# A change to a kernel

A Trainium2 kernel in raw Bass. Each change is traced through the code before it is run; then its result is given, and at the end why.

## The inputs

From the reference program:

~~~python
kernel_name = 'mk_vit_tower_cls_d4_tok_img1024_r4_e944b1'
~~~

The reference program's inputs, by name, type and shape:

~~~text
x: float32 [8, 256, 256, 1]
cls_tok: float32 [1, 1, 256]
L0_tok_Wa: float32 [1024, 1]
L0_tok_ba: float32 [1]
L0_tok_Wd1: float32 [3072, 3]
L0_tok_bd1: float32 [3]
L0_tok_Wd2: float32 [12288, 3]
L0_tok_bd2: float32 [3]
L0_tok_Wd3: float32 [49152, 3]
L0_tok_bd3: float32 [3]
L0_attn_Wk: float32 [64, 256]
L0_attn_Wv: float32 [64, 256]
L0_attn_Wq: float32 [64, 256]
L0_attn_Wg: float32 [1, 256]
L0_attn_bg: float32 [1]
L0_attn_Wo: float32 [256, 64]
L0_ffn_norm_scale: float32 [256]
L0_ffn_w_router: float32 [8, 256]
L0_ffn_w_up: float32 [8, 1024, 256]
L0_ffn_w_down: float32 [8, 256, 512]
L1_attn_Wq_down: float32 [256, 1024]
L1_attn_Wk_down: float32 [256, 1024]
L1_attn_Wv_down: float32 [256, 1024]
L1_attn_Wq_up_c: float32 [64, 8]
L1_attn_Wq_up_e: float32 [64, 8]
L1_attn_Wk_up_c: float32 [64, 8]
L1_attn_Wk_up_e: float32 [64, 8]
L1_attn_Wv_up: float32 [64, 16]
L1_attn_Wc: float32 [256, 256]
L1_ffn_w_router: float32 [16, 256]
L1_ffn_gate_up_proj: float32 [16, 256, 1024]
L1_ffn_down_proj: float32 [16, 512, 256]
L1_ffn_w_gate: float32 [512, 256]
L1_ffn_w_up: float32 [512, 256]
L1_ffn_w_down: float32 [256, 512]
L2_attn_Win_f: float32 [1024, 256]
L2_attn_convw_f: float32 [512, 4]
L2_attn_convb_f: float32 [512]
L2_attn_Wx_f: float32 [80, 512]
L2_attn_Wdt_f: float32 [512, 16]
L2_attn_bdt_f: float32 [512]
L2_attn_Alog_f: float32 [512, 32]
L2_attn_Dp_f: float32 [512]
L2_attn_Wout_f: float32 [256, 512]
L2_attn_ln_g_f: float32 [256]
L2_attn_ln_b_f: float32 [256]
L2_attn_Win_b: float32 [1024, 256]
L2_attn_convw_b: float32 [512, 4]
L2_attn_convb_b: float32 [512]
L2_attn_Wx_b: float32 [80, 512]
L2_attn_Wdt_b: float32 [512, 16]
L2_attn_bdt_b: float32 [512]
L2_attn_Alog_b: float32 [512, 32]
L2_attn_Dp_b: float32 [512]
L2_attn_Wout_b: float32 [256, 512]
L2_attn_ln_g_b: float32 [256]
L2_attn_ln_b_b: float32 [256]
L2_attn_Wfuse: float32 [256, 512]
L2_attn_bfuse: float32 [256]
L2_ffn_gate_w: float32 [8, 256]
L2_ffn_down_w: float32 [8, 64, 256]
L2_ffn_down_b: float32 [8, 64]
L2_ffn_up_w: float32 [8, 256, 64]
L2_ffn_up_b: float32 [8, 256]
L3_attn_W_Q: float32 [256, 256]
L3_attn_W_K: float32 [256, 256]
L3_attn_W_V: float32 [256, 256]
L3_attn_W_K_prime: float32 [256, 256]
L3_attn_W_O: float32 [256, 256]
L3_attn_alpha: float32 []
L3_ffn_router_w: float32 [32, 256]
L3_ffn_router_b: float32 [32]
L3_ffn_weights1: float32 [32, 256, 64]
L3_ffn_bias1: float32 [32, 64]
L3_ffn_weights2: float32 [32, 64, 256]
L3_ffn_bias2: float32 [32, 256]
~~~

## The kernel

This version passes the check below. Parts that the changes do not touch are left out, as marked.

~~~python
from contextlib import ExitStack
import numpy as np
import concourse.bass as bass
from concourse import mybir
F32 = mybir.dt.float32
BF16 = mybir.dt.bfloat16
U32 = mybir.dt.uint32
ALU = mybir.AluOpType
ACT = mybir.ActivationFunctionType
AX = mybir.AxisListType.X
P = 128
B = 8
D = 256
C = D // P
IMG = 256
T = IMG + 1
TP = 3 * P
BANK = 512
# ... lines 19 to 24 left out
def signal(nc, ctx, name):
    return ctx.enter_context(nc.semaphore(name))
class Link:
    def __init__(self, eng, sem):
        self.eng, self.sem, self.i, self.per, self.k, self.done = eng, sem, None, 0, 0, 0
    def __call__(self, ins):
        ins.then_inc(self.sem, 1)
        self.k += 1
        at = self.done + self.k
        self.eng.wait_ge(self.sem, at if self.i is None else self.i * self.per + at)
    def enter(self, i, per):
        self.done, self.k, self.i, self.per = self.done + self.k, 0, i, per
    def leave(self, rounds):
        assert self.k == self.per, (self.k, self.per)
# ... lines 39 to 50 stand in the diff
    with nc.Block() as block:
        @block.sync
        def _(sp):
            sp.dma_start(k.cls[:], cls_tok).then_inc(k.loads, 16)
            sp.wait_ge(k.loads, 16)
        @block.vector
        def _(dve):
            nc.vector.memset(k.ones[:], 1.0)
            nc.vector.memset(k.mean[:], 1.0 / D)
            nc.vector.memset(k.eps[:, 0:1], 1e-5)
            nc.vector.memset(k.eps[:, 1:2], 1e-6)
            nc.vector.memset(k.xb[:], 0.0)
            nc.vector.memset(k.ident[:], 0.0).then_inc(k.const_set, 1)
        @block.gpsimd
        def _(pool):
            pool.wait_ge(k.const_set, 1)
            nc.gpsimd.affine_select(out=k.ident[:], in_=k.ident[:], compare_op=ALU.not_equal, fill=1.0,
                                    base=0, pattern=[[-1, P]], channel_multiplier=1).then_inc(k.const_set, 1)
            pool.wait_ge(k.const_set, 2)
def section_tokens(nc, k, img, wa, wd, tok_b):
    rows = [IMG >> l for l in range(4)]
# ... lines 72 to 77 stand in the diff
        lo = sb("lo", [P, BB, cols[1], rows[0]])
# ... lines 79 to 91 left out
        sums = ctx.enter_context(nc.psum_tensor("tok_sums", [P, BANK], F32))
        back = nc.dram_tensor("tok_back", [B, D, IMG], F32).ap()
# ... lines 94 to 100 stand in the diff
                sp.dma_start(pix[:], img).then_inc(img_in, 16)
                for g in range(4):
                    for l in (1, 2, 3):
                        sp.dma_start(w[l][G * g:G * g + G], wd[l]).then_inc(w_in, 16)
                    sp.dma_start(wca[G * g:G * g + G], wa).then_inc(w_in, 16)
                sp.dma_start(bias[:], tok_b.partition_broadcast(P)).then_inc(w_in, 16)
                for bb in range(BB):
                    sp.wait_ge(rec_done, bb + 1)
                    sp.dma_start(back_out[bb], pix[:, bb].rearrange("p r n -> p (r n)")).then_inc(out_done, 16)
                sp.wait_ge(out_done, 16 * BB)
                for c in range(C):
                    sp.dma_start(k.h[:, c, :, 1:T], back_in[c]).then_inc(tok_in, 16)
                sp.wait_ge(tok_in, 16 * C)
            @block.tensor
            def _(pe):
                pe.wait_ge(dots, 1)
                nc.tensor.matmul(sums[:, 0:20], group[:], part[:], start=True, stop=True).then_inc(summed, 1)
            @block.scalar
            def _(act):
                act.wait_ge(logits, 1)
                nc.scalar.activation(ex[:], lg[:], ACT.Exp).then_inc(exped, 1)
            @block.vector
            def _(dve):
# ... lines 124 to 150 left out
                for j, l in enumerate((3, 2, 1)):
                    n = 3 * cols[l] * rows[l]
                    for bb in range(BB):
                        for s in range(3):
                            at = j * 6 + bb * 3 + s
# ... lines 156 to 181 left out
                for bb in range(BB):
                    nc.vector.tensor_scalar_mul(low[3][:, bb], low[3][:, bb], ex[:, 18 + bb:19 + bb])
                    for j, l in enumerate((3, 2, 1)):
                        for s in range(3):
                            at = j * 6 + bb * 3 + s
                            last = nc.vector.tensor_scalar_mul(det[l][:, bb, s], det[l][:, bb, s], ex[:, at:at + 1])
                link(last)
                for l in (3, 2, 1):
# ... lines 190 to 199 left out
                    for bb in range(BB):
                        L, Hh = lo[:, bb, 0:R, 0:2 * N], hi[:, bb, 0:R, 0:2 * N]
                        nc.vector.tensor_tensor(dst[:, bb, 0::2, :], L, Hh, ALU.add)
                        last = nc.vector.tensor_tensor(dst[:, bb, 1::2, :], L, Hh, ALU.subtract)
                        if l == 1:
                            last.then_inc(rec_done, 1)
# ... lines 206 to 230 stand in the diff
            if use and i >= 2:
# ... lines 232 to 234 left out
            use(B - 1)
# ... lines 236 to 267 stand in the diff
            if use:
                dve.wait_ge(k.ln_free, i + 2)
                use(i)
    return tensor, scalar, vector
def section_memory(nc, k, wqv, wk, wg, bg, wo):
    M = 64
# ... lines 274 to 279 stand in the diff
        w_qv, w_k = sb("wqv", [P, C, 2 * M]), sb("wk", [P, C, M])
        w_g, w_gd = sb("wg", [P, C]), sb("wgd", [P, C, B * B])
        w_o, nbg = sb("wo", [M, D]), sb("nbg", [P, 1])
# ... lines 283 to 289 left out
        p_s, p_r = ps("ps", [P, BANK]), ps("pr", [P, BANK])
# ... lines 291 to 303 stand in the diff
                    pool.wait_ge(s["decays"], i + 1)
                    for t in range(2):
                        part = dec[:, i % 2, t * T:t * T + P]
                        ins = nc.gpsimd.affine_select(out=part, in_=part, compare_op=ALU.is_ge, fill=0.0, base=0,
                                                      pattern=[[1, P]], channel_multiplier=-1)
                    ins.then_inc(s["masked"], 1)
            @block.tensor
            def _(pe):
# ... lines 312 to 332 left out
                def spread(i):
# ... lines 334 to 341 left out
                    nc.tensor.matmul(p_c[:, 0:T], pick[:, i, :], cum[:], start=True, stop=True).then_inc(s["spread"], 1)
# ... lines 343 to 382 left out
            def _(act):
# ... lines 384 to 419 left out
            def _(dve):
# ... lines 421 to 451 left out
                for i in range(B):
                    weigh(i)
                    if i:
                        add(i - 1)
# ... lines 456 to 462 stand in the diff
def attention_slots(A, fold):
# ... lines 464 to 466 left out
    if fold:
# ... lines 468 to 470 left out
    for u in range(-2, U + 2):
# ... lines 472 to 496 left out
        if 0 <= u + 1 < U:
            use("m", u + 1)
# ... lines 499 to 509 stand in the diff
        wq, wk = sb("wq", [P, QS, C, G * P]), sb("wk", [P, A, C, G * P])
# ... lines 511 to 527 left out
        rp = sb("rp", [P, 3, T]) if rope else None
# ... lines 529 to 531 left out
        ring = ps("ring", [P, RING, 2, BANK])
# ... lines 533 to 541 stand in the diff
        def read_out(eng, *key):
            eng.wait_ge(free[order[key] % RING], order[key] // RING + 1)
        def bank(*key):
            return ring[:, order[key] % RING]
        def released(ins, *key):
            ins.then_inc(free[order[key] % RING], 1)
# ... lines 548 to 553 left out
        with nc.Block() as block:
            @block.sync
            def _(sp):
                ld = lambda dst, src: sp.dma_start(dst, src).then_inc(s["w_in"], 16)
                if fold:
                    for j in range(3):
                        ld(fd[:, j], fold[j])
                    ld(fu[:], fold[3])
                else:
                    ld(wq[:, 0], w_q)
                    ld(wk[:, 0], w_k)
                    ld(wv[:], w_v)
                    if A == 2:
                        ld(wk[:, 1], w_k2)
                ld(wo[:], w_o)
                ld(cst[:], con["cst"][:, 0:2])
                ld(maskf[:], con["mask"])
                ld(ind[:], con["ind"])
                if rope:
# ... lines 573 to 578 stand in the diff
                    pool.wait_ge(k.ln_free, i + 2)
                    if i >= 2:
                        read_out(pool, "v", i - 2)
                    nc.gpsimd.tensor_copy(xl[:, i % 2], k.x[:, :, i, T - 1:T].broadcast_to([P, C, HEADS])).then_inc(s["xl_in"], 1)
# ... lines 583 to 613 left out
            def _(pe):
# ... lines 615 to 661 left out
                def scores(u, a, jp):
# ... lines 663 to 677 left out
                    for t in range(2):
                        for o in range(2):
                            if row:
                                j = 2 * jp + o
                                r = slice(32 * j, 32 * j + 32)
                                at, w = (t * P, (t + 1) * P) if causal else (t * 256, 256)
                                ins1 = nc.tensor.matmul(dst1[:, o, at:at + w], q[r, b1, t * P:t * P + P], kk[r, b1, a, 0:w], start=not causal, stop=not causal or t == 1)
                        for o in range(2):
                            if col:
                                j = 2 * (1 - jp) + o
                                r = slice(32 * j, 32 * j + 32)
                                at, q0 = (t * 256, t * P) if causal else (t * 256, 0)
# ... lines 690 to 716 left out
                def values(u, a):
# ... lines 718 to 879 left out
            def _(dve):
# ... lines 881 to 993 left out
                for u in range(-2, U + 2):
# ... lines 995 to 1013 left out
                    if u >= G and g == 1:
                        take_last_spread(i - 1)
# ... lines 1016 to 1030 stand in the diff
        w_in, w_x = sb("win", [P, C, 2 * DI]), sb("wx", [P, DJ, 2 * NS_ + RK])
# ... lines 1032 to 1053 left out
        py = ps("py", [P, 2, BANK])
        pm = k.ln_ps
# ... lines 1056 to 1063 stand in the diff
            return u - B * d
        def one_state(n):
            return eyeb[:, n:n + 1].broadcast_to([3 * NS_, P])
        def units(eng, body):
# ... lines 1068 to 1077 left out
        def per_unit(eng, sem, u, per):
            n = [0]
            def link(ins):
                n[0] += 1
                assert n[0] <= per
                ins.then_inc(sem, 1)
                eng.wait_ge(sem, u * per + n[0])
            return link
        with nc.Block() as block:
            @block.sync
            def _(sp):
                f, b = dirs
                first = ((w_in[:], f["win"]), (cols[:, 0], f["cols"]), (w_x[:], f["wx"]), (w_dt[2 * NS_:], f["wdt"]), (a_n[:, 0], f["alog"]),
                         (a_n[:, 1], b["alog"]), (cols[:, 1], b["cols"]), (w_out[:, 0], f["wout"]), (w_out[:, 1], b["wout"]), (w_fu[:], f["wfu"]), (lnc[:, 0, 0:2], f["ln"]),
# ... lines 1092 to 1097 stand in the diff
                for dst, src in ((w_in[:], b["win"]), (w_x[:], b["wx"]), (w_dt[2 * NS_:], b["wdt"])):
                    sp.dma_start(dst, src).then_inc(s["in_back"], 16)
                sp.wait_ge(s["f_done"], B)
                sp.dma_start(w_fu[:], b["wfu"]).then_inc(s["out_back"], 16)
            @block.gpsimd
            def _(pool):
                pool.wait_ge(k.ln_free, B + 1)
                pool.sem_inc(s["hc_done"], 4)
# ... lines 1106 to 1139 left out
                    def link(ins, w):
                        n[0] += w
                        ins.then_inc(s["soft_link"], w)
                        pool.wait_ge(s["soft_link"], u * 3 * DJ + n[0])
# ... lines 1144 to 1163 left out
                def body(u, v, d, before, after):
                    scanned, summed, c_free = Turn(u, SUB, 4), Turn(u, NCH, 2), Turn(u, NS_, 2)
# ... lines 1166 to 1216 left out
            def _(pe):
# ... lines 1218 to 1273 left out
                def variance(u):
                    pe.wait_ge(s["sqd"], u + 1)
                    for c in range(C):
                        ins = nc.tensor.matmul(pm[:, 1, 0:T], k.mean[:], k.ln_sq[:, c, :], start=(c == 0), stop=(c == C - 1))
                    ins.then_inc(s["var"], 1)
# ... lines 1279 to 1370 left out
            def _(act):
# ... lines 1372 to 1423 left out
                def square(u):
                    act.wait_ge(s["o_out"], u + 1)
                    nc.scalar.activation(k.ln_sq[:], k.ln_cen[:], ACT.Square).then_inc(s["sqd"], 1)
                def root(u):
                    act.wait_ge(s["var"], u + 1)
                    per_unit(act, s["act_tail"], u, 1)(nc.scalar.activation(k.ln_rstd[:], pm[:, 1, 0:T], ACT.Ln, bias=k.eps[:, 0:1]))
                    nc.scalar.activation(pm[:, 1, 0:T], k.ln_rstd[:], ACT.Exp, scale=-0.5).then_inc(s["std"], 1)
# ... lines 1431 to 1451 left out
                def body(u, v, d, before, after):
                    for n in range(NCH):
# ... lines 1454 to 1463 left out
                        for m in range(4):
                            free = Turn(u, SUB, 4)(4 * (n - 1) + m + 1) if n or before is not None else None
# ... lines 1466 to 1527 left out
            def _(dve):
# ... lines 1529 to 1553 left out
                def scale(u):
# ... lines 1555 to 1602 left out
                out_chunk(last, 1, 1, DJ - 1)
# ... lines 1604 to 1613 stand in the diff
        wg, wd, wu = sb("wg", [P, C, E]), sb("wd", [P, C, E * BN]), sb("wu", [P, HC, D])
        bd, bu = sb("bd", [P, HC]), sb("bu", [P, C, E])
        iota = sb("iota", [P, E])
# ... lines 1617 to 1624 left out
        hid = sb("hid", [P, 2, HC, T])
# ... lines 1626 to 1638 stand in the diff
                    if i:
                        pe.wait_ge(s["h_act"], 2 * i + half - 1)
# ... lines 1641 to 1644 left out
                    ins.then_inc(s["h_done"], 1)
                def up(i):
                    pe.wait_ge(s["h_scaled"], i + 1)
# ... lines 1648 to 1662 left out
                nc.tensor.matmul(pl[:, 0:B * E], k.ones[0:B, 0:P], diag[:].rearrange("p b e -> p (b e)"), start=True, stop=True).then_inc(s["spread"], 1)
# ... lines 1664 to 1669 left out
            def _(act):
                ln_scalar(act)
                act.wait_ge(s["sm_in"], 1)
                nc.scalar.activation(ex[:], lg[:], ACT.Exp).then_inc(s["sm_out"], 1)
                act.wait_ge(s["w_in"], 16 * 6)
                for i in range(B):
                    for j in range(HC):
                        if j % 2 == 0:
                            act.wait_ge(s["h_done"], 2 * i + j // 2 + 1)
                        if i >= 2 and j == 0:
                            act.wait_ge(s["y_done"], i - 1)
                        ins = nc.scalar.activation(hid[:, i % 2, j, :], ph[:, j // 2, j % 2, 0:T], ACT.Gelu, bias=bd[:, j:j + 1])
                        if j % 2:
                            ins.then_inc(s["h_act"], 1)
            @block.vector
            def _(dve):
# ... lines 1686 to 1690 left out
                def scale(i):
                    dve.wait_ge(s["h_act"], 2 * i + 2)
                    g = gcol[:, i, :].unsqueeze(2).broadcast_to([P, HC, T])
                    nc.vector.tensor_tensor(hid[:, i % 2], hid[:, i % 2], g, ALU.mult).then_inc(s["h_scaled"], 1)
# ... lines 1695 to 1701 left out
                nc.vector.tensor_scalar_mul(pool_[:], pool_[:], 1.0 / T).then_inc(s["pooled"], 1)
                dve.wait_ge(s["logits"], 1)
                link(nc.vector.tensor_reduce(st[:, 0:1], pl[0:B, 0:E], AX, ALU.max))
                nc.vector.tensor_scalar(lg[:], pl[0:B, 0:E], st[:, 0:1], None, ALU.subtract).then_inc(s["sm_in"], 1)
# ... lines 1706 to 1721 left out
                nc.vector.tensor_tensor(diag[:], wt[:].unsqueeze(1).broadcast_to([B, B, E]), k.ident[0:B, 0:B].unsqueeze(2).broadcast_to([B, B, E]), ALU.mult).then_inc(s["diag_set"], 1)
# ... lines 1723 to 1728 left out
                for c in range(C):
                    ins = nc.vector.tensor_tensor(bprod[:, c], gates, bu[:, c, :].unsqueeze(1).broadcast_to([P, B, E]), ALU.mult)
                link(ins)
                link(nc.vector.tensor_reduce(bias[:], bprod[:], AX, ALU.add))
                for i in range(B):
                    scale(i)
# ... lines 1735 to 1741 stand in the diff
    return min(P, NTOK - m * P)
NTOK = B * T
# ... lines 1744 to 1750 stand in the diff
    NBLK = (K * NTOK + E * (P - 1)) // P
    HID = 512
    J = HID // P
# ... lines 1754 to 1759 stand in the diff
        w_r, rb, sc = sb("wr", [P, C, E]), sb("rb", [P, E]), sb("sc", [P, C])
        iota = sb("iota", [P, 48])
        iorev, k128 = sb("iorev", [P, E]), sb("k128", [P, NCK])
        tri_f, tri = sb("trif", [P, P]), sb("tri", [P, P], BF16)
        oneb = sb("oneb", [P, P], BF16)
        zero, valid = sb("zero", [P, D]), sb("valid", [P, NCK])
# ... lines 1766 to 1776 left out
        rw = sb("rw", [P, C, E + P])
        tok = sb("tok", [P, NCK, 2 * E + D])
        rstd = sb("rstd", [P, 2, 1 + rms, T])
        if rms:
            xn, eps2 = sb("xn", [P, 2, C, T]), sb("eps2", [P, 1])
# ... lines 1782 to 1790 left out
        pu = ps("pu", [P, 2, 2, BANK])
# ... lines 1792 to 1795 left out
# ... lines 1796 to 1809 stand in the diff
        xf, hf = flat(k.x[:]), flat(k.h[:])
        per_chunk = lambda ap: ap.unsqueeze(2).broadcast_to([P, NCK, E])
        per_expert = lambda ap: ap.unsqueeze(1).broadcast_to([P, NCK, E])
# ... lines 1813 to 1820 left out
        with nc.Block() as block:
            @block.sync
            def _(sp):
                sp.dma_start(w_r[:], w_router).then_inc(s["r_in"], 16)
                sp.dma_start(iota[:], k.iota.partition_broadcast(P)).then_inc(s["r_in"], 16)
                sp.dma_start(tri_f[:], k.tri).then_inc(s["r_in"], 16)
                if rms:
                    sp.dma_start(sc[:], scale).then_inc(s["r_in"], 16)
                if top == "one":
                    sp.dma_start(rb[:], b_router.partition_broadcast(P)).then_inc(s["r_in"], 16)
                if shared:
                    sp.dma_start(up[:, WR - 1], w_up[E]).then_inc(s["s_in"], 16)
# ... lines 1833 to 1838 stand in the diff
                        sp.wait_ge(s["y_ps"], b - WR + 1)
                    if shared and b == WR - 1:
                        sp.wait_ge(s["sh_out"], B)
                    e = sp.value_load(eb[0:1, b:b + 1], min_val=0, max_val=E - 1)
                    if glu:
                        sp.dma_start(up[:, v], w_up[bass.ds(e, 1)].rearrange("o p c f -> p (o c) f")).then_inc(wsem[v], 16)
                        sp.dma_start(down[:, v], w_down[bass.ds(e, 1)].rearrange("o p c f -> p (o c) f")).then_inc(wsem[v], 16)
                    else:
                        sp.dma_start(wt[:, v], w_up[bass.ds(e, 1)].rearrange("o p f -> p (o f)")).then_inc(wsem[v], 16)
# ... lines 1848 to 1852 left out
                ahead = WR - 1
# ... lines 1854 to 1862 left out
            def _(pool):
                if rms:
                    for i in range(B):
                        pool.wait_ge(s["xn_set"], i + 1)
                        nc.gpsimd.tensor_tensor(k.h[:, :, i, :], k.h[:, :, i, :], xn[:, i % 2], ALU.add).then_inc(s["skipped"], 1)
                pool.wait_ge(s["zeroed"], 16)
                pool.wait_ge(s["routed"], 1)
                for m in range(NCK):
                    w = chunk_width(m)
                    pool.wait_ge(s["tok_set"], m + 1)
                    for j in range(K):
                        nc.gpsimd.indirect_dma_start(x_dram, bass.IndirectOffsetOnAxis(ap=slot[0:w, j, m:m + 1], axis=0), tok[0:w, m, rows], None).then_inc(scattered, 16)
                for v in range(YR):
                    pool.wait_ge(ysem[v], 16 * len(range(v, NBLK, YR)))
                for m in range(NCK):
                    w = chunk_width(m)
                    if m >= GR:
                        pool.wait_ge(s["mixed"], m - GR + 1)
                    for j in range(K):
                        nc.gpsimd.indirect_dma_start(yg[0:w, m % GR, j, :], None, y_dram, bass.IndirectOffsetOnAxis(ap=slot[0:w, j, m:m + 1], axis=0)).then_inc(gsem[m % GR], 16)
            @block.tensor
            def _(pe):
                def mean(i):
# ... lines 1886 to 1892 stand in the diff
                    if i >= 2:
                        pe.wait_ge(s["log"], i - 1)
                    for c in range(C):
                        ins = nc.tensor.matmul(pu[:, i % 2, 1, 0:T], k.mean[:], sq[i % 2][:, c, :], start=(c == 0), stop=(c == C - 1))
                    ins.then_inc(s["var"], 1)
                def turn_and_route(i):
                    if i == 0:
                        pe.wait_ge(s["rw_set"], 1)
                    for m in chunks_of[i]:
                        w = chunk_width(m)
                        at = slice(m * P, m * P + w)
# ... lines 1904 to 2009 left out
                for m in range(NCK):
# ... lines 2011 to 2017 left out
                    if m >= 2:
                        pe.wait_ge(s["combined"], m - 1)
# ... lines 2020 to 2025 stand in the diff
                def square(i):
# ... lines 2027 to 2042 stand in the diff
                        act.wait_ge(s["turned"], m + 1)
                        nc.scalar.copy(tok[0:w, m, :], pl[0:w, m % 2, 0:2 * E + D]).then_inc(s["tok_out"], 1)
                square(0)
# ... lines 2046 to 2087 left out
                def take_result(b):
# ... lines 2089 to 2091 left out
                    nc.scalar.activation(yo[:, b % YR, :], pl[:, 1, 0:D], ACT.Copy if glu else ACT.Relu).then_inc(s["y_in"], 1)
                    act.wait_ge(s["y_in"], b + 1)
                    act.dma_start(y_dram[b * P:b * P + P], yo[:, b % YR, :]).then_inc(ysem[b % YR], 16)
                if glu:
                    take_rows(0)
                for b in range(NBLK + 1):
                    if b < NBLK:
                        activate(b)
                    if glu and b + 1 < NBLK:
# ... lines 2101 to 2106 stand in the diff
                nc.vector.memset(zero[:], 0.0).then_inc(s["zero_set"], 1)
                nc.vector.memset(keep[:], 1.0)
                nc.vector.memset(oneb[:], 1.0)
                nc.vector.memset(valid[:], 1.0)
                link(nc.vector.memset(lg[:, NCK - 1, :], 0.0))
                nc.vector.memset(keep[:, :, 0:1], 0.0)
# ... lines 2113 to 2137 stand in the diff
                        dve.wait_ge(s["xn_set"], i + 1)
                        for c in range(C):
                            ins = nc.vector.scalar_tensor_tensor(out=xb[:, c], in0=xb[:, c], scalar=sc[:, c:c + 1], in1=rstd[:, i % 2, 1], op0=ALU.mult, op1=ALU.mult)
                    else:
# ... lines 2142 to 2149 stand in the diff
                wl = chunk_width(NCK - 1)
                for part in ((slice(0, P), slice(0, NCK - 1)), (slice(0, wl), slice(NCK - 1, NCK))):
# ... lines 2152 to 2243 left out
                for m in range(NCK):
# ... lines 2245 to 2254 left out
                        dve.wait_ge(s["mixed"], m + 1)
# ... lines 2256 to 2273 stand in the diff
        k.cls = sb("cls", [P, C])
        k.ones = sb("ones", [P, TP])
        k.mean = sb("mean", [P, P])
        k.ident = sb("ident", [P, P])
# ... lines 2278 to 2280 left out
        k.ln_ps = ctx.enter_context(nc.psum_tensor("ln_ps", [P, 2, BANK], F32))
        k.iota, k.tri, k.ctx = a["iota"], a["tri"], ctx
        section_constants(nc, k, a["cls"])
        section_tokens(nc, k, a["img"], a["wa"], [None, a["wd3"], a["wd2"], a["wd1"]], a["tok_b"])
# ... lines 2285 to 2300 stand in the diff
            section_attention(nc, k, "duo", False, 1.0 / DH ** 0.5, con, a["duo_q"], a["duo_k"], a["duo_v"], a["duo_o"],
                              w_k2=a["duo_k2"], alpha=a["duo_alpha"])
        if last >= 8:
            section_sparse(nc, k, "sw", 32, "one", a["sw_wr"], a["sw_w"], None, b_router=a["sw_br"])
        with nc.Block() as block:
            @block.sync
# ... lines 2307 to 2312 stand in the diff
def kmajors(w):
    E, K, M = w.shape
    return np.ascontiguousarray(w.reshape(E, K // P, P, M).transpose(0, 2, 1, 3))
def pad_rows(w):
    M = w.shape[1]
# ... lines 2318 to 2423 left out
~~~

## The check

Each version is built for the chip and then run in the instruction-level simulator with its race detector on. The run must end, and the outputs must be finite and agree with the reference within bounds. A version can fail by a data race, a semaphore race, a deadlock, NaN or inf, wrong values, a read of memory that it has not written, or a refusal by the build. The simulator fills memory that was never written with NaN and refuses most reads of bytes that still belong to an earlier tile.

## Change 1, to the kernel above

~~~diff
--- before.py
+++ after.py
@@ -39,12 +39,18 @@
         self.done, self.k, self.i = self.done + rounds * self.per, 0, None
 def settle(eng, k):
     eng.sem_inc(k.passed, 1)
-def clear(nc, k, sems):
-    with nc.Block() as block:
-        @block.vector
-        def _(dve):
-            for sem in [*sems, *k.shared]:
-                dve.sem_clear(sem)
+SHARED = ("dve_link", "act_link", "pool_link", "ln_free", "ln_mean", "ln_var", "ln_sqd", "ln_cent", "ln_std", "ln_log", "ffn_out")
+def open_section(nc, k, name):
+    k.sems = ExitStack()
+    k.dve_link, k.act_link, k.pool_link, k.ln_free, k.ln_mean, k.ln_var, k.ln_sqd, k.ln_cent, k.ln_std, k.ln_log, k.ffn_out = k.shared = [
+        signal(nc, k.sems, name + "_" + n) for n in SHARED]
+def close_section(k, sems):
+    if k.old is not None:
+        k.old.close()
+    k.old, k.stale = k.sems, [*sems, *k.shared]
+def clear_stale(eng, k):
+    for sem in k.stale:
+        eng.sem_clear(sem)
 class Kit:
     pass
 def section_constants(nc, k, cls_tok):
@@ -72,6 +78,7 @@
     cols = [8 >> l for l in range(4)]
     BB = 2
     G = 32
+    open_section(nc, k, "tokens")
     with ExitStack() as ctx:
         sb = lambda name, shape: ctx.enter_context(nc.sbuf_tensor("tok_" + name, shape, F32))
         pix = sb("pix", [P, BB, cols[0], rows[0]])
@@ -94,7 +101,7 @@
         back_out = back.rearrange("(s b) (q r) n -> s (b q) (r n)", s=BB, r=cols[0])
         back_in = back.rearrange("b (c f) n -> c f b n", c=C)
         sigs = img_in, w_in, dots, summed, logits, exped, rec_done, out_done, tok_in = tuple(
-            signal(nc, ctx, "tok_" + n) for n in ("img_in", "w_in", "dots", "summed", "logits", "exped", "rec_done", "out_done", "tok_in"))
+            signal(nc, k.sems, "tok_" + n) for n in ("img_in", "w_in", "dots", "summed", "logits", "exped", "rec_done", "out_done", "tok_in"))
         with nc.Block() as block:
             @block.sync
             def _(sp):
@@ -206,25 +213,25 @@
                     if l > 1:
                         link(last)
                         link(nc.vector.tensor_scalar_mul(dst[:], dst[:], 0.5))
-        clear(nc, k, sigs)
-def layer_norm(nc, k, block, after=None):
+        close_section(k, sigs)
+def layer_norm(nc, k, block, first=0):
     sq, rstd, ps = [k.ln_sq, k.ln_cen], k.ln_rstd, k.ln_ps
     def tensor(pe, use=None):
         def mean(i):
-            if i:
-                pe.wait_ge(k.ln_cent, i)
+            if i > first:
+                pe.wait_ge(k.ln_cent, i - first)
             for c in range(C):
                 ins = nc.tensor.matmul(ps[:, 0, 0:T], k.mean[:], k.h[:, c, i:i + 1, :], start=(c == 0), stop=(c == C - 1))
             ins.then_inc(k.ln_mean, 1)
         def variance(i):
-            pe.wait_ge(k.ln_sqd, i + 1)
-            if i:
-                pe.wait_ge(k.ln_log, i)
+            pe.wait_ge(k.ln_sqd, i - first + 1)
+            if i > first:
+                pe.wait_ge(k.ln_log, i - first)
             for c in range(C):
                 ins = nc.tensor.matmul(ps[:, 1, 0:T], k.mean[:], sq[i % 2][:, c, :], start=(c == 0), stop=(c == C - 1))
             ins.then_inc(k.ln_var, 1)
-        mean(0)
-        for i in range(B):
+        mean(first)
+        for i in range(first, B):
             if i + 1 < B:
                 mean(i + 1)
             variance(i)
@@ -236,32 +243,32 @@
     def scalar(act):
         act.preload_act_table_set("natural_log_exp_and_others")
         def square(i):
-            act.wait_ge(k.ln_cent, i + 1)
-            if i >= 2:
-                act.wait_ge(k.ln_var, i - 1)
+            act.wait_ge(k.ln_cent, i - first + 1)
+            if i - first >= 2:
+                act.wait_ge(k.ln_var, i - first - 1)
             nc.scalar.activation(sq[i % 2][:], k.x[:, :, i, :], ACT.Square).then_inc(k.ln_sqd, 1)
         def root(i):
-            act.wait_ge(k.ln_var, i + 1)
-            if i:
+            act.wait_ge(k.ln_var, i - first + 1)
+            if i > first:
                 act.wait_ge(k.ln_free, i + 1)
             nc.scalar.activation(rstd[:], ps[:, 1, 0:T], ACT.Ln, bias=k.eps[:, 0:1]).then_inc(k.ln_log, 1)
-            act.wait_ge(k.ln_log, i + 1)
+            act.wait_ge(k.ln_log, i - first + 1)
             nc.scalar.activation(rstd[:], rstd[:], ACT.Exp, scale=-0.5).then_inc(k.ln_std, 1)
-        square(0)
-        for i in range(B):
+        square(first)
+        for i in range(first, B):
             if i + 1 < B:
                 square(i + 1)
             root(i)
     def vector(dve, use=None):
         def center(i):
-            dve.wait_ge(k.ln_mean, i + 1)
+            dve.wait_ge(k.ln_mean, i - first + 1)
             nc.vector.tensor_tensor(k.x[:, :, i, :], k.h[:, :, i, :], ps[:, 0, 0:T].unsqueeze(1).broadcast_to([P, C, T]), ALU.subtract).then_inc(k.ln_cent, 1)
         def normalize(i):
-            dve.wait_ge(k.ln_std, i + 1)
+            dve.wait_ge(k.ln_std, i - first + 1)
             nc.vector.tensor_tensor(k.x[:, :, i, :], k.x[:, :, i, :], rstd[:].unsqueeze(1).broadcast_to([P, C, T]), ALU.mult).then_inc(k.ln_free, 1)
-        dve.sem_inc(k.ln_free, 1)
-        center(0)
-        for i in range(B):
+        dve.sem_inc(k.ln_free, 1 + first)
+        center(first)
+        for i in range(first, B):
             if i + 1 < B:
                 center(i + 1)
             normalize(i)
@@ -274,6 +281,7 @@
     SC = 1.0 / (M ** 0.5) / (T ** 0.5)
     T1 = T - P
     S3 = T + T1
+    open_section(nc, k, "memory")
     with ExitStack() as ctx:
         sb = lambda name, shape: ctx.enter_context(nc.sbuf_tensor("mem_" + name, shape, F32))
         ps = lambda name, shape: ctx.enter_context(nc.psum_tensor("mem_" + name, shape, F32))
@@ -291,13 +299,14 @@
         p_o, p_z = k.ln_ps, p_r
         names = ("w_in w_ready z_done exp_gate gate_one log_gate cum_set turned ccol_set qv_done qv_out keys_done keys_out spread cols decays masked "
                  "scored weighed readed reads_out out_done outed").split()
-        s = {n: signal(nc, ctx, "mem_" + n) for n in names}
+        s = {n: signal(nc, k.sems, "mem_" + n) for n in names}
         ln_tensor, ln_scalar, ln_vector = layer_norm(nc, k, None)
         with nc.Block() as block:
             @block.sync
             def _(sp):
                 for dst, src in ((w_g[:], wg), (nbg[:], bg.partition_broadcast(P)), (w_qv[:], wqv), (w_k[:], wk), (w_o[:], wo)):
                     sp.dma_start(dst, src).then_inc(s["w_in"], 16)
+                clear_stale(sp, k)
             @block.gpsimd
             def _(pool):
                 for i in range(B):
@@ -456,7 +465,7 @@
                     if i + 1 < B:
                         columns(i + 1)
                 add(B - 1)
-        clear(nc, k, s.values())
+        close_section(k, s.values())
 HEADS, DH, G, J4 = 16, 16, 4, 4
 U = B * G
 RING, NB, NE = 3, 6, 4
@@ -499,11 +508,12 @@
             if A == 2:
                 use("lk", u + 1)
     return n
-def section_attention(nc, k, tag, causal, scale, con, w_q, w_k, w_v, w_o, fold=None, rope=None, w_k2=None, alpha=None):
+def section_attention(nc, k, tag, causal, scale, con, w_q, w_k, w_v, w_o, fold=None, rope=None, w_k2=None, alpha=None, normed=0):
     A = 2 if w_k2 is not None else 1
     QS = 2 if rope else 1
     MR = 24 if rope else 16
     SW = 384 if causal else 512
+    open_section(nc, k, tag)
     with ExitStack() as ctx:
         sb = lambda name, shape, dt=F32: ctx.enter_context(nc.sbuf_tensor(tag + "_" + name, shape, dt))
         ps = lambda name, shape: ctx.enter_context(nc.psum_tensor(tag + "_" + name, shape, F32))
@@ -533,9 +543,9 @@
         po = k.ln_ps
         NEGI, SEL = 0, 1
         names = "w_in done built xl_in vl_in kb_in mp_in log_in av_done os_in og_in nlq_in pn_in".split()
-        s = {n: signal(nc, ctx, tag + "_" + n) for n in names}
-        free = [signal(nc, ctx, tag + "_free%d" % n) for n in range(RING)]
-        ln_tensor, ln_scalar, ln_vector = layer_norm(nc, k, None)
+        s = {n: signal(nc, k.sems, tag + "_" + n) for n in names}
+        free = [signal(nc, k.sems, tag + "_free%d" % n) for n in range(RING)]
+        ln_tensor, ln_scalar, ln_vector = layer_norm(nc, k, None, normed)
         order = attention_slots(A, fold)
         def done(eng, *key):
             eng.wait_ge(s["done"], order[key] + 1)
@@ -573,6 +583,7 @@
                     ld(rp[:], rope)
                 if alpha is not None:
                     ld(al[:, 0:1], alpha.partition_broadcast(P))
+                clear_stale(sp, k)
             @block.gpsimd
             def _(pool):
                 def last_token(i):
@@ -1016,15 +1027,16 @@
                         add(i - 1)
                     if 0 <= u + 1 < U:
                         lower_query(u + 1)
-        clear(nc, k, [*s.values(), *free])
+        close_section(k, [*s.values(), *free])
 DI, NS_, RK, KC = 512, 32, 16, 4
 DJ = DI // P
 NQ_ = 8
 QN = NS_ // NQ_
 TU = T + KC - 1
-def section_mamba(nc, k, con, dirs, bfuse):
+def section_mamba(nc, k, con, dirs, bfuse, normed=0):
     UN = 2 * B
     L = T - 1
+    open_section(nc, k, "mamba")
     with ExitStack() as ctx:
         sb = lambda name, shape, dt=F32: ctx.enter_context(nc.sbuf_tensor("ssm_" + name, shape, dt))
         ps = lambda name, shape: ctx.enter_context(nc.psum_tensor("ssm_" + name, shape, F32))
@@ -1056,8 +1068,8 @@
         names = ("w_first w_in w_ready eye_set rates in_back out_back x_in proj_done proj_free lead uc_done xd_done xd_out part_set part_cut stacked last_bc last_out rate_l decay_l sum_l y_last z_last dt_done "
                  "dt_free dt_exp dt_set c_done c_free b_done b_free da_done b_set hc_done y_free ys_done o_done o_out "
                  "sqd var std scaled normed f_done f_out conv_link soft_link soft_low soft_top last_link act_head act_tail").split()
-        s = {n: signal(nc, ctx, "ssm_" + n) for n in names}
-        ln_tensor, ln_scalar, ln_vector = layer_norm(nc, k, None)
+        s = {n: signal(nc, k.sems, "ssm_" + n) for n in names}
+        ln_tensor, ln_scalar, ln_vector = layer_norm(nc, k, None, normed)
         NCH = DJ * QN
         SUB = 4 * NCH
         def image(u, d):
@@ -1092,6 +1104,7 @@
                          (lnc[:, 1, 0:2], b["ln"]), (lnc[:, 0, 2], bfuse), (eye3[:], con["sel"]))
                 for n, (dst, src) in enumerate(first):
                     sp.dma_start(dst, src).then_inc(s["w_first" if n < 2 else "w_in"], 16)
+                clear_stale(sp, k)
                 sp.wait_ge(s["proj_done"], 8 * B)
                 sp.wait_ge(s["xd_done"], B)
                 sp.wait_ge(s["dt_done"], DJ * B)
@@ -1604,10 +1617,11 @@
                 out_last(last)
                 scale(last)
                 add(last, 1)
-        clear(nc, k, s.values())
+        close_section(k, s.values())
 def section_adapters(nc, k, w_g, w_d, b_d, w_u, b_u):
     E, BN = 8, 64
     HC = E * BN // P
+    open_section(nc, k, "adapters")
     with ExitStack() as ctx:
         sb = lambda name, shape, dt=F32: ctx.enter_context(nc.sbuf_tensor("ada_" + name, shape, dt))
         ps = lambda name, shape: ctx.enter_context(nc.psum_tensor("ada_" + name, shape, F32))
@@ -1626,13 +1640,14 @@
         pl = ps("pl", [P, BANK])
         ph = ps("ph", [P, 2, 2, BANK])
         py = k.ln_ps
-        s = {n: signal(nc, ctx, "ada_" + n) for n in "w_in pooled logits sm_in sm_out diag_set spread gates_set h_done h_act h_scaled y_done y_out".split()}
+        s = {n: signal(nc, k.sems, "ada_" + n) for n in "w_in pooled logits sm_in sm_out diag_set spread gates_set h_done h_act h_scaled y_done y_out".split()}
         ln_tensor, ln_scalar, ln_vector = layer_norm(nc, k, None)
         with nc.Block() as block:
             @block.sync
             def _(sp):
                 for dst, src in ((wg[:], w_g), (wd[:], w_d), (wu[:], w_u), (bd[:], b_d), (bu[:], b_u), (iota[:], k.iota[0:E].partition_broadcast(P))):
                     sp.dma_start(dst, src).then_inc(s["w_in"], 16)
+                clear_stale(sp, k)
             @block.tensor
             def _(pe):
                 def down(i, half):
@@ -1735,7 +1750,7 @@
                     if i:
                         add(i - 1)
                 add(B - 1)
-        clear(nc, k, s.values())
+        close_section(k, s.values())
 NTOK = B * T
 NCK = -(-NTOK // P)
 def chunk_width(m):
@@ -1744,7 +1759,7 @@
 NCK = -(-NTOK // P)
 def chunk_width(m):
     return min(P, NTOK - m * P)
-def section_sparse(nc, k, tag, E, top, w_router, w_up, w_down, b_router=None, scale=None, shared=False):
+def section_sparse(nc, k, tag, E, top, w_router, w_up, w_down, b_router=None, scale=None, shared=False, ahead=0):
     K = 2 if top == "softmax2" else 1
     rms = top == "softmax2"
     glu = top != "one"
@@ -1754,6 +1769,7 @@
     WR, XR, YR, GR = (3, 4, 3, 4) if glu else (6, 6, 4, 4)
     XB = 1 if glu else 2
     EH = E // 2 if E > 16 else E
+    open_section(nc, k, tag)
     with ExitStack() as ctx:
         sb = lambda name, shape, dt=F32: ctx.enter_context(nc.sbuf_tensor(tag + "_" + name, shape, dt))
         ps = lambda name, shape: ctx.enter_context(nc.psum_tensor(tag + "_" + name, shape, F32))
@@ -1796,14 +1812,15 @@
         names = ("r_in s_in zero_set zeroed rw_set mean cent sqd var log std free xn_set skipped turned tok_out hot_in ranked gate_in exp_in gate_set "
                  "tok_set routed xt_ps xt_in up_done g_act hid_in ht_ps ht_in y_ps y_in mixed ym_ps combined "
                  "sh_up sh_act sh_hid sh_out sh_add").split()
-        s = {n: signal(nc, ctx, tag + "_" + n) for n in names}
-        wsem = [signal(nc, ctx, tag + "_w_in%d" % v) for v in range(WR)]
-        xsem = [signal(nc, ctx, tag + "_x_in%d" % v) for v in range(XR)]
-        ysem = [signal(nc, ctx, tag + "_y_out%d" % v) for v in range(YR)]
+        s = {n: signal(nc, k.sems, tag + "_" + n) for n in names}
+        wsem = [signal(nc, k.sems, tag + "_w_in%d" % v) for v in range(WR)]
+        xsem = [signal(nc, k.sems, tag + "_x_in%d" % v) for v in range(XR)]
+        ysem = [signal(nc, k.sems, tag + "_y_out%d" % v) for v in range(YR)]
         scattered = signal(nc, k.ctx, tag + "_scattered")
         gsem = [signal(nc, k.ctx, tag + "_g_in%d" % v) for v in range(GR)]
         sq = [k.ln_sq, k.ln_cen]
         rows = slice(E, E + D)
+        ends = {((i + 1) * T - 1) // P: i for i in range(ahead)}
         chunks_of = [[m for m in range(NCK) if (m * P + chunk_width(m) - 1) // T == i] for i in range(B)]
         n_r = 3 + (1 if rms else 0) + (1 if top == "one" else 0)
         flat = lambda ap: ap.rearrange("p c b t -> p c (b t)")
@@ -1833,6 +1850,7 @@
                     sp.dma_start(down[:, WR - 1], w_down[E]).then_inc(s["s_in"], 16)
                 sp.wait_ge(s["zero_set"], 1)
                 sp.dma_start(x_dram.rearrange("(r p) d -> p r d", p=P), zero[:].unsqueeze(1).broadcast_to([P, NBLK, D])).then_inc(s["zeroed"], 16)
+                clear_stale(sp, k)
                 def load_weights(b):
                     v = b % WR
                     if b >= WR:
@@ -1886,7 +1904,7 @@
                     if i >= 2:
                         pe.wait_ge(s["cent"], i - 1)
                     for c in range(C):
-                        ins = nc.tensor.matmul(pu[:, i % 2, 0, 0:T], k.mean[:], k.h[:, c, i, :], start=(c == 0), stop=(c == C - 1))
+                        ins = nc.tensor.matmul(pu[:, i % 2, 0, 0:T], k.mean[:], k.h[:, c, i % B, :], start=(c == 0), stop=(c == C - 1))
                     ins.then_inc(s["mean"], 1)
                 def variance(i):
                     pe.wait_ge(s["sqd"], i + 1)
@@ -2020,6 +2038,11 @@
                     for c in range(C):
                         ins = nc.tensor.transpose(pl[:, m % 2, c * P:c * P + w], src[:, c * P:c * P + P], k.ident[0:w, 0:w])
                     ins.then_inc(s["ym_ps"] if K == 2 else s["mixed"], 1)
+                    if m - 1 in ends:
+                        pe.wait_ge(s["combined"], m)
+                        mean(B + ends[m - 1])
+                    if m - 3 in ends:
+                        variance(B + ends[m - 3])
             @block.scalar
             def _(act):
                 act.preload_act_table_set("natural_log_exp_and_others")
@@ -2027,16 +2050,17 @@
                     act.wait_ge(s["cent"], i + 1)
                     if i >= 2:
                         act.wait_ge(s["var"], i - 1)
-                    nc.scalar.activation(sq[i % 2][:], k.x[:, :, i, :], ACT.Square).then_inc(s["sqd"], 1)
+                    nc.scalar.activation(sq[i % 2][:], k.x[:, :, i % B, :], ACT.Square).then_inc(s["sqd"], 1)
                 def root(i):
                     act.wait_ge(s["var"], i + 1)
                     if i >= 2:
                         act.wait_ge(s["free"], i - 1)
-                    if rms:
+                    if rms and i < B:
                         nc.scalar.activation(rstd[:, i % 2, 1], pu[:, i % 2, 1, 0:T], ACT.Ln, bias=eps2[:, 0:1], scale=1.0 + 1e-6)
                     nc.scalar.activation(rstd[:, i % 2, 0], pu[:, i % 2, 1, 0:T], ACT.Ln, bias=k.eps[:, 0:1]).then_inc(s["log"], 1)
                     act.wait_ge(s["log"], i + 1)
-                    nc.scalar.activation(rstd[:, i % 2], rstd[:, i % 2], ACT.Exp, scale=-0.5).then_inc(s["std"], 1)
+                    r = rstd[:, i % 2] if i < B else rstd[:, i % 2, 0]
+                    nc.scalar.activation(r, r, ACT.Exp, scale=-0.5).then_inc(s["std"], 1)
                 def take_tokens(i):
                     for m in chunks_of[i]:
                         w = chunk_width(m)
@@ -2101,6 +2125,13 @@
                         take_rows(b + 1)
                     if b:
                         take_result(b - 1)
+                if ahead:
+                    act.preload_act_table_set("natural_log_exp_and_others")
+                for i in range(ahead + 1):
+                    if i < ahead:
+                        square(B + i)
+                    if i:
+                        root(B + i - 1)
             @block.vector
             def _(dve):
                 link = Link(dve, k.dve_link)
@@ -2113,25 +2144,16 @@
                 nc.vector.memset(valid[:, NCK - 1:NCK], 0.0)
                 if not glu:
                     nc.vector.memset(ht[64:65, :, :], 1.0)
-                dve.wait_ge(s["r_in"], 16 * n_r)
-                nc.vector.tensor_copy(tri[:], tri_f[:])
-                nc.vector.tensor_scalar(iorev[:], iota[:, 0:E], -1.0, float(E), ALU.mult, ALU.add)
-                link(nc.vector.tensor_scalar(k128[:], iota[:, 0:NCK], float(P), None, ALU.mult))
-                link(nc.vector.memset(valid[0:chunk_width(NCK - 1), NCK - 1:NCK], 1.0))
                 if rms:
                     nc.vector.memset(eps2[:], 1e-11)
-                for c, (at, eye) in enumerate(((0, E), (P, 0))):
-                    nc.vector.tensor_copy(rw[:, c, at:at + E], w_r[:, c, :])
-                    ins = nc.vector.tensor_copy(rw[:, c, eye:eye + P], k.ident[:])
-                ins.then_inc(s["rw_set"], 1)
                 def center(i):
                     dve.wait_ge(s["mean"], i + 1)
-                    nc.vector.tensor_tensor(k.x[:, :, i, :], k.h[:, :, i, :], pu[:, i % 2, 0, 0:T].unsqueeze(1).broadcast_to([P, C, T]), ALU.subtract).then_inc(s["cent"], 1)
+                    nc.vector.tensor_tensor(k.x[:, :, i % B, :], k.h[:, :, i % B, :], pu[:, i % 2, 0, 0:T].unsqueeze(1).broadcast_to([P, C, T]), ALU.subtract).then_inc(s["cent"], 1)
                 def normalize(i):
                     dve.wait_ge(s["std"], i + 1)
-                    xb = k.x[:, :, i, :]
+                    xb = k.x[:, :, i % B, :]
                     by = lambda g: rstd[:, i % 2, g].unsqueeze(1).broadcast_to([P, C, T])
-                    if rms:
+                    if rms and i < B:
                         if i >= 2:
                             dve.wait_ge(s["skipped"], i - 1)
                         nc.vector.tensor_tensor(xn[:, i % 2], xb, by(0), ALU.mult).then_inc(s["xn_set"], 1)
@@ -2142,8 +2164,18 @@
                         ins = nc.vector.tensor_tensor(xb, xb, by(0), ALU.mult)
                     ins.then_inc(s["free"], 1)
                 center(0)
+                center(1)
+                dve.wait_ge(s["r_in"], 16 * n_r)
+                nc.vector.tensor_copy(tri[:], tri_f[:])
+                nc.vector.tensor_scalar(iorev[:], iota[:, 0:E], -1.0, float(E), ALU.mult, ALU.add)
+                link(nc.vector.tensor_scalar(k128[:], iota[:, 0:NCK], float(P), None, ALU.mult))
+                link(nc.vector.memset(valid[0:chunk_width(NCK - 1), NCK - 1:NCK], 1.0))
+                for c, (at, eye) in enumerate(((0, E), (P, 0))):
+                    nc.vector.tensor_copy(rw[:, c, at:at + E], w_r[:, c, :])
+                    ins = nc.vector.tensor_copy(rw[:, c, eye:eye + P], k.ident[:])
+                ins.then_inc(s["rw_set"], 1)
                 for i in range(B):
-                    if i + 1 < B:
+                    if 0 < i < B - 1:
                         center(i + 1)
                     normalize(i)
                 dve.wait_ge(s["tok_out"], NCK)
@@ -2256,18 +2288,20 @@
                     src = pl[:, m % 2, 0:C * P].rearrange("p (c t) -> p c t", c=C)[:, :, 0:w]
                     dst = hf[:, :, m * P:m * P + w]
                     nc.vector.tensor_tensor(dst, dst, src, ALU.add).then_inc(s["combined"], 1)
+                    if m - 1 in ends:
+                        center(B + ends[m - 1])
+                    if m - 4 in ends:
+                        normalize(B + ends[m - 4])
                 dve.wait_ge(s["combined"], NCK)
-        clear(nc, k, [*s.values(), *wsem, *xsem, *ysem])
+                if ahead:
+                    dve.wait_ge(s["free"], B + ahead)
+        close_section(k, [*s.values(), *wsem, *xsem, *ysem])
 def build(nc, a, out, last):
     with ExitStack() as ctx:
         sb = lambda name, shape, dt=F32: ctx.enter_context(nc.sbuf_tensor(name, shape, dt))
         k = Kit()
-        (k.const_set, k.loads, k.dve_link, k.act_link, k.pool_link, k.ln_free, k.ln_mean, k.ln_var, k.ln_sqd, k.ln_cent,
-         k.ln_std, k.ffn_out, k.stored, k.passed) = [signal(nc, ctx, name) for name in (
-             "const_set", "loads", "dve_link", "act_link", "pool_link", "ln_free", "ln_mean", "ln_var", "ln_sqd", "ln_cent",
-             "ln_std", "ffn_out", "stored", "passed")]
-        k.ln_log = signal(nc, ctx, "ln_log")
-        k.shared = [k.dve_link, k.act_link, k.pool_link, k.ln_free, k.ln_mean, k.ln_var, k.ln_sqd, k.ln_cent, k.ln_std, k.ln_log, k.ffn_out]
+        k.const_set, k.loads, k.stored, k.passed = [signal(nc, ctx, name) for name in ("const_set", "loads", "stored", "passed")]
+        k.old, k.stale = None, []
         k.h = sb("h", [P, C, B, T])
         k.x = sb("x", [P, C, B, T])
         k.xb = sb("xb", [P, C, TP])
@@ -2285,16 +2319,16 @@
         if last >= 1:
             section_memory(nc, k, a["mem_wqv"], a["mem_wk"], a["mem_wg"], a["mem_bg"], a["mem_wo"])
         if last >= 2:
-            section_sparse(nc, k, "moe0", 8, "softmax2", a["moe0_r"], a["moe0_up"], a["moe0_down"], scale=a["moe0_scale"])
+            section_sparse(nc, k, "moe0", 8, "softmax2", a["moe0_r"], a["moe0_up"], a["moe0_down"], scale=a["moe0_scale"], ahead=B - 2)
         con = {"cst": a["cst"], "ind": a["ind"], "mask": a["mask"]}
         if last >= 3:
             section_attention(nc, k, "lat", True, 1.0 / DH ** 0.5, con, None, None, None, a["lat_o"],
-                              fold=(a["lat_qd"], a["lat_kd"], a["lat_vd"], a["lat_up"]), rope=a["rope"])
+                              fold=(a["lat_qd"], a["lat_kd"], a["lat_vd"], a["lat_up"]), rope=a["rope"], normed=B - 2)
         if last >= 4:
-            section_sparse(nc, k, "moe1", 16, "sigmoid1", a["moe1_r"], a["moe1_up"], a["moe1_down"], shared=True)
+            section_sparse(nc, k, "moe1", 16, "sigmoid1", a["moe1_r"], a["moe1_up"], a["moe1_down"], shared=True, ahead=B - 2)
         if last >= 5:
             section_mamba(nc, k, {"sel": a["sel"]}, [{n: a["ssm_%s_%s" % (n, d)] for n in ("win", "wx", "wdt", "wout", "wfu", "cols", "alog", "ln")} for d in "fb"],
-                          a["ssm_bfuse"])
+                          a["ssm_bfuse"], normed=B - 2)
         if last >= 6:
             section_adapters(nc, k, a["ada_wg"], a["ada_wd"], a["ada_bd"], a["ada_wu"], a["ada_bu"])
         if last >= 7:
@@ -2307,6 +2341,10 @@
             def _(sp):
                 sp.dma_start(out, k.h[:]).then_inc(k.stored, 16)
                 sp.wait_ge(k.stored, 16)
+            @block.vector
+            def _(dve):
+                clear_stale(dve, k)
+        k.old.close()
 def kmajor(w):
     K, M = w.shape
     return np.ascontiguousarray(w.reshape(K // P, P, M).transpose(1, 0, 2))
~~~

### Trace

1. Hunks in order.
- `clear` (a Vector-only block after each section) becomes `open_section`, `close_section` and `clear_stale`. The eleven shared semaphores become per-section, and all section semaphores but `scattered` and `gsem` live in `k.sems`.
- Tokens: opens and closes only.
- `layer_norm` gains `first`: counts are shifted by `first`, and `ln_free` starts at `1 + first`.
- Memory, attention, mamba, adapters: semaphores in `k.sems`, and `clear_stale(sp, k)` on SP. Attention and mamba take `normed`.
- Sparse: `ahead`, `ends`, indices `i % B` on `k.h`/`k.x`. PE, ACT and DVE add `mean`, `variance`, `square`, `root`, `center`, `normalize` for i = 8..13, on `pu`, `ln_sq`/`ln_cen` and `rstd`. Setup on DVE moves behind `center(0)`, `center(1)`.
- `build`: four permanent signals, `ahead=B - 2` for moe0/moe1, `normed=B - 2` for lat/mamba, last clear on DVE, `k.old.close()`.

2. Semaphore lifetime. Tokens closes: `k.old` is None, then `k.old` = tokens, `k.stale` = tokens' list. Memory opens fresh signals while tokens' are still held, so no id is shared. Memory's SP clears tokens' list. Memory's close runs `k.old.close()`, returning tokens' ids, now cleared, and makes memory's list stale. moe0 may receive tokens' ids at zero. Can a clear meet a use? The cleared ids are used only in the previous block, and their next owners work in the following block. The removed `clear` likewise relied on the block boundary for waits of the preceding block. Every section after tokens has `clear_stale(sp, k)`, and the final block clears the last list before closing. `scattered` and `gsem` stay in `k.ctx` and out of the lists, as before.

3. Do the semaphores fit? Widest overlap is moe1 with mamba. moe1: 40 names + 3 + 4 + 3 + 11 shared = 61. mamba: 53 names + 11 = 64. Permanent: 4 + 5 (moe0) + 5 (moe1) = 14. Total 139, against 256 per core as the Trainium skill's overview states. How many the builder reserves is not printed. Names are prefixed by section and distinct, `memory_` against `mem_` included.

4. Moved setup on DVE. `center(1)` now precedes the `rw_set` increment. Does PE reach `mean(1)` before `turn_and_route(0)` waits on `rw_set`? In the old order `center(1)` preceded `normalize(0)`, and routing image 0 needs `normalize(0)`. PE must therefore issue `mean(1)` before that routing, or the old kernel would have hung. The loop `if 0 < i < B - 1` gives center 2..7 at i = 1..6, so each of 0..7 occurs once. `eps2` is set before `center(0)`, whose `cent` increment ACT awaits before `root(0)`. The valid column's 0.0 is followed by `link(k128)` before the 1.0. `Link` counts ordinals, so the interleaved `cent` increments do not disturb it.

5. Chunks. NTOK = 2056, NCK = 17. `ends`: 256//128 = 2, then 4, 6, 8, 10, 12, so {2:0, 4:1, 6:2, 8:3, 10:4, 12:5}. PE means run at m = 3,5,..,13; variances at m = 5,7,..,15; DVE centers at 3,..,13; normalizes at 6,8,..,16. All lie below 17, so all six images complete.

6. First trip. At m = 3 PE transposes chunk 3, waits `combined` >= 3 (chunks 0..2 added), then runs `mean(8)` over image 0, tokens 0..256. Chunk 2 covers 256..383, so image 0 is final. DVE may be adding chunk 3 (384..511, image 1) at the time: disjoint bytes. DVE then adds chunk 3, which needs only PE's earlier transposes, and waits `mean` >= 9. Its read of `k.h` after its own write is ordered by combined → PE → mean. No cycle.

7. Middle and last trips. At m = 5 PE does `mean(9)` (`cent` >= 8, met) and `variance(8)`, which needs `sqd` >= 9; ACT's `square(8)` needs `cent` >= 9 from m = 3. DVE does `center(9)`. ACT order is square 8, square 9, root 8, square 10, root 9. `square(9)` needs `cent` 10, and `root(8)` needs `var` 9 and `free` >= 7. DVE at m = 6 waits `std` >= 9: everything ahead of it comes from m <= 5. At m = 8 `normalize(9)` needs root 9 behind `square(10)`, whose `cent` 11 comes at m = 7. Last: `center(13)` at m = 13, `variance(13)` at PE m = 15, `root(13)` with `free` >= 12 (from `normalize(11)` at m = 12), `normalize(13)` at m = 16. No deadlock. The closing wait is `free` >= 14, equal to 8 + 6.

8. Buffers in those trips. `pu[:, i%2, 0]`: `mean(10)` waits `cent` >= 9, so `center(8)` has read it. `pu[:, i%2, 1]`: `variance(10)` waits `log` >= 9, the Ln of root 8. Means and variances use separate banks, so PE's `mean` does not meet the ACT reader in one bank, nor its `variance` the DVE reader, which the Trainium skill's PSUM page says would collide. `sq[0]`: `square(10)` waits `var` >= 9. `rstd[:, 0]`: `root(8)` needs `free` >= 7, past `normalize(6)`. Does `root` leave group 1 stale in rms? For i >= 8 both Exp and normalize use group 0 only. `normalize` reads `k.x` from `center` through cent → sqd → var → std.

9. Is anything still reading `pu` or `k.x` at `mean(8)`? PE waits `combined` >= 3, after gathers that needed every `ysem`, which follow the `y_dram` stores and activations. DVE reads before the combination are covered by `combined`, since the VectorE queue is strict FIFO and its earlier work precedes that increment. Some expert and shared lines are left out, and the verdict does not rest on them. PE reads of `k.x` precede the `mean` increment, and matmuls complete in program order as the TensorE page states.

10. Name `ahead`: `ahead = WR - 1` stands inside SP's function, so it is local there; ACT and DVE see the parameter. For sw, `ends` is empty and `range(1)` does nothing.

11. Next section, first = 6. `ln_free` starts at 7; image 5 needs `i + 2` = 7, met by data normalized before the block boundary. Image 6 needs 8, image 7 needs 9: `normalize(6)`, `normalize(7)`. `root(7)` waits `ln_free` >= 8. `mean(7)` waits `ln_cent` >= 1, `variance(7)` waits `ln_log` >= 1, `square(7)` waits `ln_cent` >= 2; all match. Mamba's Pool waits B + 1 = 9, reached exactly. `k.eps[:, 0:1]` is used in both places, so values agree.

12. Two places stay partly open. `if use and i >= 2` with first = 6 would skip early `use` calls if lat or mamba pass `use`; those calls are left out. An early consumer of `ln_free` >= 2 is now released by a sequencer increment, so an unseen DVE setup write guarded only by it would race; the printed names `built`, `w_ready`, `eye_set` suggest separate signals, and no printed line shows the fault.

13. Weighing. Counts, banks and lifetimes agree throughout. The riskiest new access is `mean(8)` reading `k.h` and overwriting `pu` during the combination; `pe.wait_ge(s["combined"], m)` closes it. The remaining doubt is the unseen guards of step 12 and the semaphore total of 139. The forecast is a pass.

Verdict before the run: it passes the check (chance of passing: 79 in 100).

### Result

The version passed the check. It also gave the right result on a Trainium2 chip.

## Why change 1 passed

A near version failed with a data race:

~~~text
RaceCondition: Single-core race (core 0)
READ(moe0_eps2) without proper synchronization with prior op WRITE(moe0_eps2) which is DVE instruction #234, but this READ is only synchronized with DVE instructions through #229.
Prior Instruction I-3923 : DVE Memset wait:S[moe0_dve_link]>=3 out=[dt.float32@moe0_eps2_set:[[1, 128], [1, 1]]] mode=Const constant=758115327 
Current Instruction I-3318 : ACT Activation wait:S[moe0_var]>=1 out=[dt.float32@moe0_rstd_set+257:[[1028, 128], [1, 257]]] in=[dt.float32@moe0_pu_set+512:[[2048, 128], [1, 257]], dt.float32@moe0_eps2_set:[[1, 128], [1, 1]], 1.000001, 0] func=ActivationFunctionType.Ln 
~~~

From that version to this one:

~~~diff
--- before.py
+++ after.py
@@ -2145,4 +2145,6 @@
                 if not glu:
                     nc.vector.memset(ht[64:65, :, :], 1.0)
+                if rms:
+                    nc.vector.memset(eps2[:], 1e-11)
                 def center(i):
                     dve.wait_ge(s["mean"], i + 1)
@@ -2169,6 +2171,4 @@
                 link(nc.vector.tensor_scalar(k128[:], iota[:, 0:NCK], float(P), None, ALU.mult))
                 link(nc.vector.memset(valid[0:chunk_width(NCK - 1), NCK - 1:NCK], 1.0))
-                if rms:
-                    nc.vector.memset(eps2[:], 1e-11)
                 for c, (at, eye) in enumerate(((0, E), (P, 0))):
                     nc.vector.tensor_copy(rw[:, c, at:at + E], w_r[:, c, :])
~~~

The near version breaks at the `eps2` fill for moe0. Change 1 moves part of the DVE setup behind `center(0)` and `center(1)`. ACT's `root(0)` reads `bias=eps2[:, 0:1]` after `act.wait_ge(s["var"], i + 1)`, and no semaphore belongs to `eps2` itself. It is covered if the fill precedes a DVE compute instruction whose increment ACT has already awaited. Here `nc.vector.memset(eps2[:], 1e-11)` stands before `center(0)`. That instruction's `cent` increment leads through `square(0)`, `sqd` and `variance(0)` to `var`.

The near version kept the fill in the moved block, after `link(nc.vector.memset(valid[0:chunk_width(NCK - 1)...` and before `rw_set`. The message names the pair: DVE Memset #234, waiting `moe0_dve_link` >= 3, against the ACT Ln waiting `moe0_var` >= 1, synchronized only through #229. That is likely `center(1)`, whose `cent` `square(1)` awaits, since the fill is the fifth DVE instruction after it in the near version's code. `rw_set` comes later and is not awaited by ACT in any printed line.

The deciding rule comes from the message and the code: an increment on a DVE compute instruction covers DVE instructions up to the one carrying it, none behind it. The kernel before the change was safe because its whole setup, `eps2` included, stood ahead of `center(0)`. The near version on a chip: not run.

The trace in hindsight. The forecast was right. Step 4 decided it: it noted that `eps2` is set before `center(0)`, whose `cent` increment ACT awaits before `root(0)`, exactly the order that the near version lost. Step 13 ranked `mean(8)` as riskier and did not name `eps2` again.

Recounted: 40 + 10 + 11 = 61, 53 + 11 = 64, 14 permanent, 139 in all; `ends` is 2, 4, 6, 8, 10, 12; the last `free` is 14.

Steps 9 and 12 rested partly on left-out lines. The simulator pass settles for the checker the skipped `use` calls, the early `ln_free` value and the semaphore total. The chip run gave the right result, which shows no harm there but proves no ordering.

To carry over. When setup writes move behind an instruction whose increment starts a cross-engine chain, list each constant in the moved block and find, for its first reader on another engine, an awaited increment carried by that write or a later one on the writing engine.
